# A change to a kernel

A Trainium2 kernel in raw Bass. Each change is traced through the code before it is run; then its result is given, and at the end why.

## The inputs

From the reference program:

~~~python
kernel_name = 'mk_gnn_resnorm_d2_gnn_r8_7307f8'
~~~

The reference program's inputs, by name, type and shape:

~~~text
x: float32 [12500, 160]
src: int32 [200000]
dst: int32 [200000]
edge_attr_16: float32 [200000, 16]
edge_attr_4: float32 [200000, 4]
node_vec1: float32 [12500, 1]
L0_gnn_gamma_s: float32 [64]
L0_gnn_beta_s: float32 [64]
L0_gnn_gamma_v: float32 [32]
L0_gnn_Ws_src: float32 [64, 64]
L0_gnn_Wv_src: float32 [32, 32]
L0_gnn_Ws_dst: float32 [64, 64]
L0_gnn_Wv_dst: float32 [32, 32]
L0_gnn_W_rbf: float32 [16, 224]
L0_gnn_W_alpha: float32 [96, 64]
L0_gnn_alpha_dot: float32 [1, 4, 16]
L0_gnn_Ws_val: float32 [96, 64]
L0_gnn_Wv_val: float32 [128, 32]
L0_gnn_Wg: float32 [64, 32]
L0_gnn_w2_ss: float32 [64]
L0_gnn_w2_sv: float32 [64]
L0_gnn_w2_vs: float32 [32]
L0_gnn_w2_vv0: float32 [32]
L0_gnn_w2_vv1: float32 [32]
L0_gnn_Ws_vlin: float32 [96, 64]
L0_gnn_Wv_vlin: float32 [128, 32]
L0_gnn_Wps: float32 [64, 64]
L0_gnn_Wpv: float32 [32, 32]
L1_gnn_Wfc1: float32 [16, 64]
L1_gnn_Wfc2: float32 [64, 192]
L1_gnn_Wsc0: float32 [64, 64]
L1_gnn_Wsc1: float32 [32, 32]
L1_gnn_Wl1_0: float32 [64, 64]
L1_gnn_Wl1_1: float32 [32, 32]
L1_gnn_Wl2_s: float32 [96, 64]
L1_gnn_Wl2_v: float32 [96, 32]
L1_gnn_Wa: float32 [96, 1]
~~~

## The kernel

This version passes the check below. Parts that the changes do not touch are left out, as marked.

~~~python
import math
from contextlib import ExitStack
import numpy as np
import concourse.bass as bass
from concourse import mybir
P = 128
TILES = 4
GROUP = TILES * P
RING = 4
CS, CV = 64, 32
D = CS + 3 * CV
HEADS, AS, AV = 4, 16, 8
HW = AS + 3 * AV
HROW = HEADS * (HW + 1)
WN = 2 * CS + 3 * CV
WE = 192
# ... lines 17 to 32 stand in the diff
ENGINE = mybir.EngineType
def wait(engine, sem, value):
    if not isinstance(value, int) or value > 0:
        engine.wait_ge(sem, value)
class Count:
    def __init__(self, sem, round_, per):
        self.sem, self.base, self.n = sem, round_ * per, 0
# ... lines 40 to 44 left out
    shape = list(ap.shape)
    shape.insert(axis, size)
    return ap.unsqueeze(axis).broadcast_to(shape)
def row(ap):
    return ap.partition_broadcast(P)
def numbers(nc, engine, row, at, high, low=0):
    _, values = nc.values_load_multi_w_load_instructions(
        row[0:1, bass.ds(at, RING)], engines=[engine], min_val=low, max_val=high,
        skip_runtime_bounds_check_because="the staircase makes the row from sorted targets within these bounds")
# ... lines 54 to 70 left out
def staircase(nc, name, first_dst, units, blocks, unit_row, slot_row, b128, keep, until_row, block_row, ident):
    steps = staircase_steps(units, blocks)
    chunks = first_dst.shape[1]
    halves = [(c, min(steps, c + 512)) for c in range(0, steps, 512)]
    with ExitStack() as ctx:
        def sb(n, shape, dt=F32):
            return ctx.enter_context(nc.sbuf_tensor(f"{name}_{n}", shape, dt))
# ... lines 78 to 81 left out
        idx = sb("idx", [P, chunks])
# ... lines 83 to 93 left out
        psum = [ctx.enter_context(nc.psum_tensor(f"{name}_ps{h}", [P, 512], F32)) for h in range(len(halves))]
        loaded = ctx.enter_context(nc.semaphore(f"{name}_loaded"))
# ... lines 96 to 124 left out
        def _(dve):
# ... lines 126 to 135 left out
            dve.wait_ge(done, d.up(nc.vector.tensor_tensor(corner[:], fb[:], idx[:], ALU.add)))
# ... lines 137 to 156 left out
            d.up(nc.vector.tensor_copy(slot_row[:], slot[:]))
            d.up(nc.vector.memset(block_row[:], 0))
# ... lines 159 to 186 stand in the diff
    with engine.Fori(1, chunks // 2) as j:
        for r in range(2):
            body(j * 2 + r, r, j)
def in_pairs_to_last(engine, chunks, body):
    for r in range(2):
        body(r, r, 0)
    with engine.Fori(1, chunks // 2 - 1) as j:
        for r in range(2):
# ... lines 195 to 215 stand in the diff
        xnorm = sb("xnorm", [P, 2, CHUNK, D])
        stat = sb("stat", [P, 2 * CHUNK])
# ... lines 218 to 223 left out
        o = sb("o", [P, 2, CHUNK, 2 * D])
        pt = [ctx.enter_context(nc.psum_tensor(f"t_pt{i}", [P, 512], F32)) for i in range(2)]
# ... lines 226 to 234 stand in the diff
        ROOT_AT = 4
        xv = xn.rearrange("(c b p) f -> c p b f", b=CHUNK, p=P)
# ... lines 237 to 250 stand in the diff
            sp.dma_start(gamma_s[:], row(w["gamma_s"])).then_inc(weights, 16)
            sp.dma_start(beta_s[:], row(w["beta_s"])).then_inc(weights, 16)
            sp.dma_start(gamma_v[:], row(w["gamma_v"])).then_inc(weights, 16)
            sp.wait_ge(zeroed, 4)
            for side, (ws, wv) in enumerate((("Ws_src", "Wv_src"), ("Ws_dst", "Wv_dst"))):
                at = side * D
                sp.dma_start(wa[0:CS, at:at + CS], w[ws]).then_inc(weights, 16)
                for comp in range(3):
                    to = at + CS + comp * CV
                    into = wa[CS + comp * CV:CS + (comp + 1) * CV, to:to + CV] if comp < 2 else wb[:, to:to + CV]
                    sp.dma_start(into, w[wv]).then_inc(weights, 16)
            def store(c, r):
                if isinstance(c, int) and c < 0:
                    return
# ... lines 265 to 313 stand in the diff
                if not isinstance(c, int) or c < chunks:
                    act.wait_ge(own, c * NORMED + SPREADS)
# ... lines 316 to 320 left out
            def body(c, r, j):
                for b in range(CHUNK):
                    n, slot = c * CHUNK + b, (b + r) % 2
                    if b < CHUNK - 1 or not isinstance(c, int) or c < chunks - 1:
                        copy(n + 1, 1 - slot)
                    if b == ROOT_AT:
                        roots(c + 1)
                    act.wait_ge(multiplied, n + 1)
                    if b == 0:
                        wait(act, stored[r], j * 32)
                    nc.scalar.activation(o[:, r, b, :], po[slot][:, 0:2 * D], ACT.Copy).then_inc(taken, 1)
# ... lines 332 to 335 left out
        def _(pe):
            pe.wait_ge(weights, 16 * n_weights)
# ... lines 338 to 343 left out
            def body(c, r, j):
                for b in range(CHUNK):
                    n, slot = c * CHUNK + b, (b + r) % 2
                    if b < CHUNK - 1:
                        turn(c, r, b + 1, 1 - slot)
                    elif not isinstance(c, int) or c < chunks - 1:
                        turn(c + 1, 1 - r, 0, 1 - slot)
                    pe.wait_ge(taken, copied(n))
                    into = po[slot][:, 0:2 * D].rearrange("p (s f) -> p s f", s=2)
                    nc.tensor.matmul(into[:, :, 0:P], xt[:, slot, 0:P], by_side(wa)[:, :, 0:P],
                                     start=True, stop=True)
                    nc.tensor.matmul(into[:, :, P:D], xt[0:CV, slot, P:2 * P], by_side(wb)[:, :, P:D],
                                     start=True, stop=True).then_inc(multiplied, 1)
# ... lines 357 to 359 left out
        def _(dve):
            for bank in pt:
                nc.vector.memset(bank[:, P:2 * P], 0.0).then_inc(zeroed, 1)
            dve.wait_ge(weights, 16 * n_weights)
            def body(c, r, j):
                s, v, rows = x[:, r, :, 0:CS], x[:, r, :, CS:D], xnorm[:, r]
                d = Count(own, c, NORMED)
                dve.wait_ge(loaded[r], (j + 1) * 16)
# ... lines 368 to 379 left out
                d.up(nc.vector.tensor_scalar(stat[:, 0:CHUNK], stat[:, 0:CHUNK], 1.0 / CS, EPS, ALU.mult, ALU.add))
                k = d.up(nc.vector.tensor_reduce(stat[:, CHUNK:], sq[:, :, CS:D], AX, ALU.add))
# ... lines 382 to 390 stand in the diff
                dve.wait_ge(own, k)
                d.up(nc.vector.tensor_tensor(xc[:], xc[:], bc(rinv[:, 0:CHUNK], 2, CS), ALU.mult))
                k = d.up(nc.vector.tensor_tensor(rows[:, :, CS:D], v, bc(rinv[:, CHUNK:], 2, 3 * CV), ALU.mult))
                dve.wait_ge(own, k)
                k = d.up(nc.vector.tensor_tensor(xc[:], xc[:], bc(gamma_s[:], 1, CHUNK), ALU.mult))
                for comp in range(3):
                    of_comp = rows[:, :, CS + comp * CV:CS + (comp + 1) * CV]
                    d.up(nc.vector.tensor_tensor(of_comp, of_comp, bc(gamma_v[:], 1, CHUNK), ALU.mult))
# ... lines 399 to 407 stand in the diff
    T = TILES
    HD = HEADS * AS
    with ExitStack() as ctx:
        def sb(n, shape, dt=F32):
            return ctx.enter_context(nc.sbuf_tensor(f"e_{n}", shape, dt))
        def psum(n, size=512):
# ... lines 414 to 421 stand in the diff
        dot = sb("dot", [CS, HEADS])
        w_gate = sb("w_gate", [MID, CV + HEADS])
        w_v1 = sb("w_v1", [P, 2 * CV])
        w_v2 = sb("w_v2", [P, 2 * CV])
        by_head_h1, by_head_h2 = sb("by_head_h1", [P, 2 * CV]), sb("by_head_h2", [MID, CV + HD])
# ... lines 427 to 429 left out
        w_hs = sb("w_hs", [P, HD + CV + HEADS])
        scale_1, scale_2 = sb("scale_1", [P, 1]), sb("scale_2", [MID, 1])
# ... lines 432 to 438 stand in the diff
        vy = sb("vy", [P, T, 3, CV])
# ... lines 440 to 444 left out
        hidden = sb("hidden", [P, 2, GROUP])
# ... lines 446 to 456 left out
        radial_w = ps_w[:].rearrange("p (t k) -> p t k", k=256)
# ... lines 458 to 464 left out
        ps_h = psum("ps_h", 1024)
# ... lines 466 to 468 left out
        weights, zeroed, scaled, setup, ones_set = (sem("weights"), sem("zeroed"), sem("scaled"), sem("setup"),
                                                    sem("ones_set"))
# ... lines 471 to 477 stand in the diff
        first = sem("first")
# ... lines 479 to 485 left out
        headed = sem("headed")
        kept = sem("kept")
        leaked = sem("leaked")
        scaled_v = sem("scaled_v")
        FIRST, SECOND, THIRD = 12, 9, 2
        MSG, VY, TURNED, DOT2, DOT3, CROSS3, DONE_S = 2, 3, 4, 5, 6, 8, 10
        MIXED, SUMMED, GV, VY_2, TURNED_2, DOT2_2 = 1, 2, 3, 4, 5, 6
        msg_v = msg[:, :, CS:D].rearrange("p t (x c) -> p t x c", x=3)
        m1_pairs = m1[:, :, MID + CS:MID + 2 * P].rearrange("p t (x k c) -> p t x k c", x=3, k=2)
        m2_pairs = m2[:, :, 0:6 * CV].rearrange("p t (x k c) -> p t x k c", x=3, k=2)
        W_SS, W_VS, W_SV, W_VV0, W_VV1 = 0, CS, MID, MID + CS, MID + CS + CV
# ... lines 497 to 500 left out
        def rounds(engine, body):
# ... lines 502 to 504 left out
            if last > 1:
                with engine.Fori(1, last) as i:
                    for r in range(RING):
                        body(i * RING + r, r, i)
            for r in range(RING):
# ... lines 510 to 523 stand in the diff
            (by_head_h1[0:CS, 0:CV], vlin[CS:P]), (by_head_h1[CS:P, CV:2 * CV], vlin[CS:P]),
            (by_head_h2[0:CS, 0:CV], vlin[CS:P]), (by_head_h2[CS:MID, CV:CV + HD], w["Ws_vlin"][CS:MID]),
            (by_head_hs[CS:P, 0:HD], w["Ws_vlin"][0:CS]), (by_head_hs[CS:P, HD:HD + CV], vlin[0:CS]),
# ... lines 527 to 532 stand in the diff
            rows = slice(hd * AS, (hd + 1) * AS)
            placements += [(dot[rows, hd:hd + 1], alpha_dot[hd]),
                           (w_hs[rows, HD + CV + hd:HD + CV + hd + 1], alpha_dot[hd])]
        block = ctx.enter_context(nc.Block())
        @block.sync
        def _(sp):
# ... lines 539 to 546 stand in the diff
                sp.dma_start(idx[:, r, :], idx_d[u]).then_inc(idx_in[r], 16)
                wait(sp, radial, u - (RING - 1))
                load_basis(sp, rbf[:, r, :], rbf_d, at, rbf_in[r])
            rounds(sp, load)
        @block.gpsimd
        def _(pool):
# ... lines 553 to 555 left out
            def gather(u, r, i):
# ... lines 557 to 559 left out
                wait(pool, first, (u - RING) * FIRST + MSG if not isinstance(u, int) or u >= RING else 0)
                pool.sem_inc(issued, 1)
# ... lines 562 to 568 left out
            def body(u, r, i):
                gather(u + 3, (r + 3) % RING, i + (r + 3) // RING)
# ... lines 571 to 575 left out
        def _(pe):
            pe.wait_ge(scaled, 1)
            nc.tensor.transpose(ps_t[0][0:CS, 0:MID], w_first[:, CS:2 * CS], ident[0:MID, 0:MID])
            nc.tensor.transpose(ps_t[0][0:CS, P:P + MID], w_first[:, 0:CS], ident[0:MID, 0:MID]).then_inc(setup, 1)
            pe.wait_ge(scaled, 2)
# ... lines 581 to 593 stand in the diff
                for t in range(T):
                    channels = rows(t).shape[1]
                    last = nc.tensor.transpose(ps_t[bank][0:channels, t * P:(t + 1) * P], rows(t), ident[:])
# ... lines 597 to 605 left out
            def first_layer(u):
                pe.wait_ge(taken, turn(u, False, 1))
                nc.tensor.matmul(ps_t[1][:], w_first[:], m1t[0:MID, 0, :], start=True, stop=True).then_inc(turned, 1)
# ... lines 609 to 646 left out
            def body(u, r, i):
                scalars(u)
                vectors(u)
                if present(u + 1):
                    radial_weights(u + 1, (r + 1) % RING, i + (r + 1) // RING)
                last_block(u)
                first_layer(u)
                values(u - 2)
                mix(u)
                second_blocks(u - 1)
                heads(u - 1, (r - 1) % 2)
# ... lines 658 to 664 left out
        def _(act):
            act.wait_ge(ones_set, 1)
            def rotations(r):
                vector = y[:, r, :, 1:4]
                lanes, tiles, components = vector.ap
                return bass.AP(vector.tensor, vector.offset, [lanes, tiles, [components[0], 3], components])
            def take(place, bank, into):
                act.wait_ge(turned, place)
                rows = into.shape[0]
                nc.scalar.activation(into, ps_t[bank][0:rows, :], ACT.Copy).then_inc(taken, 1)
# ... lines 675 to 696 left out
            def harmonics(u, r):
# ... lines 698 to 713 left out
            def second_with_y0(v, r):
# ... lines 715 to 719 left out
                for t in range(T):
                    into = m2[:, t, 0:6 * CV].rearrange("p (x k c) -> p x k c", x=3, k=2)
# ... lines 722 to 729 left out
            def store(v, slot):
# ... lines 731 to 733 left out
                act.dma_start(h_d[v], h_rows[:, slot].rearrange("p t k -> p (t k)")).then_inc(stored[slot], 16)
# ... lines 735 to 753 left out
            for slot in range(2):
                act.wait_ge(stored[slot], 16 * (groups // 2))
        @block.vector
        def _(dve):
            dve.wait_ge(weights, 16 * len(placements))
            by = lambda tile, factor: nc.vector.tensor_scalar(tile, tile, factor, None, ALU.mult)
            r2, r3 = 1.0 / math.sqrt(2.0), 1.0 / math.sqrt(3.0)
            for tile, factor in (
                    (w_rbf[:, W_VV0:W_VV0 + CV], r3), (w_rbf[:, W_VV1:WN], r2),
# ... lines 763 to 769 stand in the diff
            heads_inmost(w_hs[CS:P, 0:HD], by_head_hs[CS:P, 0:HD], scale_ss[CS:P, 0:1])
            heads_inmost(w_hs[CS:P, HD:HD + CV], by_head_hs[CS:P, HD:HD + CV], scale_sv[CS:P, 0:1])
            for x in range(2):
                part = slice(x * CV, (x + 1) * CV)
                heads_inmost(w_h1[:, part], by_head_h1[:, part], scale_1[:, 0:1])
            heads_inmost(w_h2[:, 0:CV], by_head_h2[:, 0:CV], scale_2[:, 0:1])
            heads_inmost(w_h2[:, CV:CV + HD], by_head_h2[:, CV:CV + HD], scale_2[:, 0:1]).then_inc(scaled, 1)
            dve.wait_ge(setup, 1)
            nc.vector.tensor_copy(w_val[:], ps_t[0][0:CS, 0:MID])
            nc.vector.tensor_copy(w_hid[:], ps_t[0][0:CS, P:P + MID]).then_inc(scaled, 1)
            dve.wait_ge(setup, 2)
            nc.vector.tensor_copy(w_gate[:, 0:CV], ps_t[1][0:MID, 0:CV])
            nc.vector.tensor_scalar(w_gate[:, CV:CV + HEADS], ps_t[1][0:MID, CV:CV + HEADS], 0.2, None,
                                    ALU.mult).then_inc(scaled, 1)
            mult = lambda out, a, b: nc.vector.tensor_tensor(out, a, b, ALU.mult)
            add = lambda out, a, b: nc.vector.tensor_tensor(out, a, b, ALU.add)
            subtract = lambda out, a, b: nc.vector.tensor_tensor(out, a, b, ALU.subtract)
# ... lines 787 to 921 left out
def softmax(nc, dst_windows, logits, ident, sums):
    tiles = logits.shape[1]
    parts = tiles // SEG_TILES
    edges_on = SEG_TILES * P
    with ExitStack() as ctx:
        def sb(n, shape, dt=F32):
            return ctx.enter_context(nc.sbuf_tensor(f"s_{n}", shape, dt))
        def sem(n):
            return ctx.enter_context(nc.semaphore(f"s_{n}"))
# ... lines 931 to 934 left out
        rows = sb("rows", [parts, HEADS, edges_on])
# ... lines 936 to 944 left out
        loaded, own, turned, taken, back, ended, expd = (sem("loaded"), sem("dve"), sem("turned"), sem("taken"),
                                                        sem("back"), sem("ended"), sem("exp"))
# ... lines 947 to 1055 left out
    T = TILES
# ... lines 1057 to 1059 left out
        def sb(n, shape, dt=F32):
            return ctx.enter_context(nc.sbuf_tensor(f"r_{n}", shape, dt))
        def sem(n):
            return ctx.enter_context(nc.semaphore(f"r_{n}"))
# ... lines 1064 to 1070 left out
        loaded = [sem(f"loaded{i}") for i in range(RING)]
# ... lines 1072 to 1074 left out
        def rounds(engine, body, size=steps):
# ... lines 1076 to 1083 left out
        def numbered_rounds(engine, load, body, size=steps):
# ... lines 1085 to 1156 left out
            def body(s, r, i, held):
                hots(s + EARLY, *ahead(r, i, EARLY))
                add(s - 1, (r - 1) % RING, held)
# ... lines 1160 to 1170 left out
            def body(s, r, i, given):
                pe.reg_alu(clamped[r], given, 0, ALU.max)
                unit = pe.snap(clamped[r], min_val=0, max_val=groups - 1)
                slot = pe.snap((unit % UNITS) * T)
                pe.wait_ge(weighed, unit + 1)
                pe.wait_ge(hot, s + 1)
                wait(pe, added, s - (RING - 1))
                for t in range(T):
                    last = nc.tensor.matmul(ps[r][:, 0:HROW + 1], onehot[:, r, t, :],
                                            h[:, bass.ds(slot + t, 1), :].rearrange("p a k -> p (a k)"),
                                            start=t == 0, stop=t == T - 1)
                last.then_inc(multiplied, 1)
# ... lines 1183 to 1206 left out
def middle(nc, xn, sums, factor_d, table, resid_d, idx_d, sources, sources_in, w, w1, ident):
    chunks = xn.shape[0] // P // CHUNK
    with ExitStack() as ctx:
        def sb(n, shape, dt=F32):
            return ctx.enter_context(nc.sbuf_tensor(f"m_{n}", shape, dt))
        def sem(n):
            return ctx.enter_context(nc.semaphore(f"m_{n}"))
        x, x1, proj = (sb(n, [P, 2, CHUNK, D]) for n in ("x", "x1", "proj"))
        z, zc, zq = (sb(n, [P, CHUNK, D]) for n in ("z", "zc", "zq"))
        rest = sb("rest", [P, 2, CHUNK, D + 1])
# ... lines 1217 to 1227 left out
        zeroed, weights, scaled, averaged, normed, completed = (
            sem(n) for n in ("zeroed", "weights", "scaled", "averaged", "normed", "completed"))
        rooted, turned, multiplied, taken = (sem(n) for n in ("rooted", "turned", "multiplied", "taken"))
        x_in, factor_in, stored = ([sem(f"{n}{r}") for r in range(2)] for n in ("x_in", "factor_in", "stored"))
# ... lines 1232 to 1237 left out
        placements = []
# ... lines 1239 to 1278 left out
            def body(c, r, j):
                load_x(c + 1, 1 - r)
                wait(sp, completed, (c - 1) * COMPLETE)
                if within(c - 2):
                    store(c - 2, r)
                sp.dma_start(factor[:, r], factor_d[c]).then_inc(factor_in[r], 16)
# ... lines 1285 to 1331 left out
            def body(c, r, j):
                averages(c, r)
                if within(c - 2):
                    rows(c - 2, r, j - 1, 1, ROOT_AT, c - 1)
# ... lines 1336 to 1373 left out
            def body(c, r, j):
                def next_average(slot):
                    turn_average(c + 1, 1 - r, 0, slot)
                def oldest_rows(slot):
                    turn_rows(chunks - 2, 0, 0, slot)
                if within(c - 2):
                    averages(c, r, lambda slot: turn_rows(c - 2, r, 0, slot))
                    rows(c - 2, r, 1, next_average if within(c + 1) else oldest_rows)
                else:
                    averages(c, r, next_average)
# ... lines 1384 to 1388 left out
        def _(dve):
# ... lines 1390 to 1395 left out
            def average(c, r, j):
# ... lines 1397 to 1407 left out
                for lo, size, at in (*((x * AV, AV, CS + x * CV) for x in range(3)), (3 * AV, AS, 0)):
                    into = agg[:, r, :, at:at + HEADS * size].rearrange("p b (h k) -> p b k h", h=HEADS)
# ... lines 1410 to 1435 left out
            def body(c, r, j):
                def next_average():
                    average(c + 1, 1 - r, j + r)
                if within(c - 1):
                    normalise(c - 1, 1 - r, j - 1 + r, next_average)
                else:
                    next_average()
                complete(c - 2, r)
# ... lines 1444 to 1448 left out
def edges1(nc, idx_d, y_d, rbf_d, table, unit_row, slot_row, b128, keep, until_row, sources, sources_in, w1, iota, room, sums_d, issued):
    steps = b128.shape[1]
    groups = idx_d.shape[0]
    T = TILES
    HALF = GROUP // 2
# ... lines 1454 to 1456 left out
    with ExitStack() as ctx:
        def sb(n, shape, dt=F32):
            return ctx.enter_context(nc.sbuf_tensor(f"f_{n}", shape, dt))
        def sem(n):
            return ctx.enter_context(nc.semaphore(f"f_{n}"))
        def ring_sem(n, size):
            return [sem(f"{n}{r}") for r in range(size)]
        free = room[:].rearrange("p a b -> p (a b)")
        def of_room(at, *shape):
            part = free[:, at:at + math.prod(shape)]
            names = "xyz"[:len(shape)]
            return part.rearrange(f"p ({' '.join(names)}) -> p {' '.join(names)}", **dict(zip(names, shape)))
        W0, W2, W1, W3 = 0, CS, CS + CV, 2 * CS + CV
        turn_row = sb("turn_row", [1, steps], I32)
        unit_back = sb("unit_back", [1, steps], I32)
# ... lines 1472 to 1481 stand in the diff
        dot = sb("dot", [P, T, CV])
# ... lines 1483 to 1486 left out
        onehot = of_room(RING * T * ACC1, RING, T, P)
# ... lines 1488 to 1499 stand in the diff
            sem(n) for n in ("hid", "silu", "radial", "weighted", "product", "hot", "multiplied", "added", "copied",
# ... lines 1501 to 1503 left out
        def rounds(engine, body, size=steps):
# ... lines 1505 to 1512 left out
        def numbered_rounds(engine, load, body, size=steps):
# ... lines 1514 to 1524 left out
        def present(s):
            return not isinstance(s, int) or 0 <= s < steps
        def ahead(r, i, by):
            return (r + by) % RING, i + (r + by) // RING
# ... lines 1529 to 1541 stand in the diff
            def body(s, r, i, unit):
                at = sp.snap(unit * GROUP)
                wait(sp, hid, s - (RING - 1))
                load_basis(sp, rbf[:, r, :], rbf_d, at, rbf_in[r])
                wait(sp, weighted, s - (RING - 1))
                sp.dma_start(y[:, r], y_d[unit]).then_inc(attrs_in[r], 16)
                wait(sp, near, (s - (RING - 1)) * 2)
                sp.dma_start(dst[:, r, :], idx_d[unit][:, T:2 * T]).then_inc(attrs_in[r], 16)
            numbered_rounds(sp, units, body)
        @block.gpsimd
        def _(pool):
            pool.wait_ge(sources_in, 16)
            def tell(r, part):
                pool.wait_ge(gathered[r], (part + 1) * 16 * T)
                pool.sem_inc(landed, 1)
            def copy(u, place):
                nc.gpsimd.tensor_copy(src[:, place, :],
                                      sources[:, bass.ds((groups - RING - u) * T, RING * T)]).then_inc(copied, 1)
            def fetch(part, place, first, last=False):
                u = part * RING
                if not first:
# ... lines 1563 to 1565 left out
                    pool.sem_inc(issued, 1)
                pool.wait_ge(copied, part + 1)
                pool.sem_inc(issued, 1)
                for r in range(RING):
                    for t in range(T):
                        at = (RING - 1 - r) * T + t
# ... lines 1572 to 1590 left out
            for part in range(turns * PARTS, parts):
                fetch(part, part % PARTS, False, part == parts - 1)
            tell(RING - 1, parts - 1)
# ... lines 1594 to 1608 stand in the diff
                    return
                pe.wait_ge(silu, s + 1)
                wait(pe, product, (s - 1) * PRODUCT)
                for n in range(T // 2):
                    for half in range(2):
                        t = half * 2 + n
                        rows = slice(half * CS, (half + 1) * CS)
# ... lines 1616 to 1628 left out
            def body(s, r, i):
                hidden_layer(s + AHEAD + 1, *ahead(r, i, AHEAD + 1))
                radial_weights(s + AHEAD, *ahead(r, i, AHEAD))
                sums(s, r, i)
# ... lines 1633 to 1638 left out
        def _(act):
            def activate(s, r, i):
                if not present(s):
# ... lines 1642 to 1648 stand in the diff
                    return
# ... lines 1650 to 1675 left out
            def store(s, r, slot):
# ... lines 1677 to 1679 left out
                act.dma_start(sums_d[slot], acc[:, r, :]).then_inc(stored[r], 16)
            def body(s, r, i, slot):
                activate(s + AHEAD + 1, *ahead(r, i, AHEAD + 1))
                take_weights(s + AHEAD, *ahead(r, i, AHEAD))
                hots(s + 2, *ahead(r, i, 2))
                store(s - RING, r, slot)
# ... lines 1686 to 1696 left out
            for r in range(RING):
                act.wait_ge(stored[r], 16 * (steps // RING))
        @block.vector
        def _(dve):
# ... lines 1701 to 1705 left out
            round_(nc.vector.tensor_copy(keep_back[:, 1:steps], keep[:, :0:-1]))
# ... lines 1707 to 1717 stand in the diff
                d = Count(product, s, PRODUCT)
                w = of_tiles[r % 2]
                turn = dve.value_load(turn_row[0:1, bass.ds(s, 1)], min_val=0, max_val=groups - 1)
# ... lines 1721 to 1755 left out
            def body(s, r, i):
                products(s, r, i, lambda: add(s - 2, *ahead(r, i, -2)))
# ... lines 1758 to 1761 left out
def final(nc, sums_d, factor_d, resid_d, out, w1, ident):
    blocks = resid_d.shape[0] // P
    chunks = blocks // CHUNK
    PARTS = ACC1 // P
    with ExitStack() as ctx:
        def sb(n, shape, dt=F32):
            return ctx.enter_context(nc.sbuf_tensor(f"l_{n}", shape, dt))
        def sem(n):
            return ctx.enter_context(nc.semaphore(f"l_{n}"))
        sums = sb("sums", [P, 2, CHUNK, ACC1])
# ... lines 1772 to 1781 left out
        po = [ctx.enter_context(nc.psum_tensor(f"l_po{i}", [P, 512], F32)) for i in range(2)]
        zeroed, weights, shared, finished, rooted, turned, multiplied, taken = (
            sem(n) for n in ("zeroed", "weights", "shared", "finished", "rooted", "turned", "multiplied", "taken"))
        sums_in, rest_in, stored = ([sem(f"{n}{r}") for r in range(2)] for n in ("sums_in", "rest_in", "stored"))
# ... lines 1786 to 1797 left out
        placements = []
# ... lines 1799 to 1820 left out
            def body(c, r, j):
                wait(sp, turned, (c - 1) * CHUNK)
                sp.dma_start(sums[:, r], sv[c]).then_inc(sums_in[r], 16)
                if not isinstance(c, int) or c >= 2:
                    sp.wait_ge(finished, (c - 2) * FINISH + ADDED)
                sp.dma_start(resid[:, r], rv[c]).then_inc(rest_in[r], 16)
                sp.dma_start(factor[:, r], factor_d[c]).then_inc(rest_in[r], 16)
                wait(sp, finished, (c - 1) * FINISH)
                store(c - 2, r)
# ... lines 1830 to 1854 left out
            def body(c, r, j):
                for b in range(CHUNK):
                    slot = (b + r) % 2
                    if b < CHUNK - 1:
                        turn(c, r, j, b + 1, 1 - slot)
                    elif not isinstance(c, int) or c < chunks - 1:
                        turn(c + 1, 1 - r, j + r, 0, 1 - slot)
                    product(c * CHUNK + b, slot)
# ... lines 1863 to 1874 left out
            def body(c, r, j):
                for b in range(CHUNK):
                    n, slot = c * CHUNK + b, (b + r) % 2
                    if b < CHUNK - 1 or not isinstance(c, int) or c < chunks - 1:
                        copy(n + 1, 1 - slot)
                    if b == ROOT_AT:
                        roots(c - 1)
                    act.wait_ge(multiplied, n + 1)
                    if b == 0:
                        act.wait_ge(shared, (c + 1) * SHARE)
                        wait(act, finished, (c - 1) * FINISH)
                    nc.scalar.activation(conv[:, r, b, :], po[slot][:, 0:1 + D], ACT.Copy,
                                         scale=share[:, r, b:b + 1]).then_inc(taken, 1)
# ... lines 1888 to 1891 left out
        def _(dve):
# ... lines 1893 to 1901 left out
            def finish(c, r, j):
# ... lines 1903 to 1915 left out
                wait(dve, stored[r], j * 16)
                norm_steps(nc, dve, d, z[:], zc[:], zq[:], stat, root[:], rinv[:], rooted, c, o[:, r])
                assert d.n == FINISH
            def body(c, r, j):
                shares(c, r, j)
                finish(c - 1, 1 - r, j if r else j - 1)
            in_pairs(dve, chunks, body)
            finish(chunks - 1, 1, chunks // 2 - 1)
def message_passing(nc, xn, idx, harmonics, rbf, dst_windows, dst_tiles, first_dst, factor, w, w1, out):
    padded, groups = xn.shape[0], idx.shape[0]
    blocks = padded // P
    tiles = groups * TILES
    def dram(name, shape):
        return nc.dram_tensor(name, shape, F32, kind="Internal").ap()
    table_src, table_dst = dram("table_src", [padded, D]), dram("table_dst", [padded, D])
# ... lines 1931 to 1943 stand in the diff
                ctx.enter_context(nc.sbuf_tensor("b128", [P, steps], F32)),
                ctx.enter_context(nc.sbuf_tensor("keep", [P, steps], F32)))
        until_row = ctx.enter_context(nc.sbuf_tensor("until_row", [1, first_dst.shape[1] * P], I32))
        block_row = ctx.enter_context(nc.sbuf_tensor("block_row", [1, steps + RING], I32))
        staircase(nc, "walk", first_dst, groups, blocks, *rows, until_row, block_row, ident)
        unit_row, slot_row, b128, keep = rows
# ... lines 1950 to 1962 stand in the diff
_W1 = ["Wfc1", "Wfc2", "Wsc0", "Wsc1", "Wl1_0", "Wl1_1", "Wl2_s", "Wl2_v", "Wa"]
# ... lines 1964 to 1968 left out
    def pad(a, size, fill=0):
# ... lines 1970 to 1987 left out
        "idx": np.concatenate([tiled(s, TILES), tiled(d, TILES)], 2),
        "harmonics": tiled(y[:, [0, 1, 2, 3, 1, 2]], TILES),
# ... lines 1990 to 1995 left out
def kernel(**inputs):
# ... lines 1997 to 2003 left out
    def given(name, a):
        a = np.ascontiguousarray(a)
        arrays[name] = a
        return nc.dram_tensor(name, a.shape, _mybir.dt.from_np(a.dtype), kind="ExternalInput").ap()
    laid = [given(name, a) for name, a in _layout(*graph).items()]
    w = {k: given("w0_" + k, inputs["L0_gnn_" + k]) for k in _W0}
    w1 = {k: given("w1_" + k, inputs["L1_gnn_" + k]) for k in _W1}
# ... lines 2011 to 2015 left out
~~~

## The check

Each version is built for the chip and then run in the instruction-level simulator with its race detector on. The run must end, and the outputs must be finite and agree with the reference within bounds. A version can fail by a data race, a semaphore race, a deadlock, NaN or inf, wrong values, a read of memory that it has not written, or a refusal by the build. The simulator fills memory that was never written with NaN and refuses most reads of bytes that still belong to an earlier tile. The race detector takes semaphore waits and drains, with what follows from them, as order. Queue order serves between TensorE's matmuls and transposes, except in the row-tile case below; on another engine it does not order a compute instruction's write after an earlier compute instruction's read, whatever the distance. It also counts as data races, when nothing orders them, two engines on one PSUM bank and 32-partition quadrant, reads included; two matmuls from different row tiles of one tiling mode into one bank and quadrant; and two Pool instructions in which different Q7 cores both read or both write the same 16 partitions, the cores being counted from each operand's start partition. A wait on an engine's compute instruction covers its earlier compute instructions. Most reads of SBUF or PSUM bytes last written under another tensor's name are refused, padding included.

## Change 1, to the kernel above

~~~diff
--- before.py
+++ after.py
@@ -17,16 +17,14 @@
 SPARE = 2 * RING
 SEG_TILES = 16
 CHUNK = 7
-PAIRS = ((0, 0), (1, 0), (2, 0), (0, 1), (1, 1), (0, 2))
-PARTS_OF_PAIRS = (3, 2, 1)
-BASIS = 16 * len(PAIRS)
+LANES = 32
+BASES = 16
 MID = CS + CV
 ACC1 = 4 * MID
 EPS = 1e-5
 FAR = 1.0e38
 F32 = mybir.dt.float32
 I32 = mybir.dt.int32
-BF16 = mybir.dt.bfloat16
 ALU = mybir.AluOpType
 ACT = mybir.ActivationFunctionType
 AX = mybir.AxisListType.X
@@ -159,28 +157,10 @@
             dve.wait_ge(done, d.base + d.n)
             k = d.up(nc.vector.tensor_copy(block_row[:, 1:steps + 1], b[0:1, :]))
             dve.wait_ge(done, k)
-def split_weight(nc, dve, whole, rest, parts, parted):
-    take = lambda k, source: nc.vector.tensor_copy(parts[:, k, :], source).then_inc(parted, 1)
-    leave = lambda k, source: nc.vector.tensor_tensor(rest, source, parts[:, k, :], ALU.subtract).then_inc(parted, 1)
-    take(0, whole)
-    dve.wait_ge(parted, 1)
-    leave(0, whole)
-    dve.wait_ge(parted, 2)
-    take(1, rest)
-    dve.wait_ge(parted, 3)
-    leave(1, rest)
-    dve.wait_ge(parted, 4)
-    take(2, rest)
-def load_basis(engine, into, basis_d, at, sem):
-    row = 0
-    for parts in PARTS_OF_PAIRS:
-        rows = 16 * parts
-        engine.dma_start(into[row:row + rows, :], basis_d[0:rows, bass.ds(at, GROUP)]).then_inc(sem, 16)
-        row += rows
-def stack_weight(engine, parts, stacked, sem):
-    n = parts.shape[0]
-    for g, (_, part) in enumerate(PAIRS):
-        engine.dma_start(stacked[g * n:(g + 1) * n, :], parts[:, part, :]).then_inc(sem, 16)
+def load_basis(engine, into, rbf_d, at, sem):
+    size = into.shape[1]
+    for k in range(GROUP // size):
+        engine.dma_start(into[k * LANES:k * LANES + BASES, :], rbf_d[:, bass.ds(at + k * size, size)]).then_inc(sem, 16)
 def in_pairs(engine, chunks, body):
     for r in range(2):
         body(r, r, 0)
@@ -195,21 +175,14 @@
             body(j * 2 + r, r, j)
     for r in range(2):
         body(chunks - 2 + r, r, chunks // 2 - 1)
-def prepare(nc, rbf_d, basis_d, xn, table_src, table_dst, w, ident, issued):
+def prepare(nc, xn, table_src, table_dst, w, ident):
     blocks = xn.shape[0] // P
     chunks = blocks // CHUNK
-    bases = rbf_d.shape[0]
-    lines = P // bases
-    whole = rbf_d.rearrange("k (a n) -> (k a) n", a=lines)
-    size = whole.shape[1] // chunks
-    assert size * chunks == whole.shape[1]
     with ExitStack() as ctx:
         def sb(n, shape, dt=F32):
             return ctx.enter_context(nc.sbuf_tensor(f"t_{n}", shape, dt))
         def sem(n):
             return ctx.enter_context(nc.semaphore(f"t_{n}"))
-        piece, remain = sb("piece", [P, 2, size]), sb("remain", [P, 2, size])
-        part = sb("part", [P, 2, 3, size], BF16)
         x = sb("x", [P, 2, CHUNK, D])
         xc = sb("xc", [P, CHUNK, CS])
         sq = sb("sq", [P, CHUNK, D])
@@ -226,9 +199,7 @@
         po = [ctx.enter_context(nc.psum_tensor(f"t_po{i}", [P, 512], F32)) for i in range(2)]
         zeroed, weights, own, rooted = sem("zeroed"), sem("weights"), sem("dve"), sem("rooted")
         turned, multiplied, taken = sem("turned"), sem("multiplied"), sem("taken")
-        rounded, left = sem("rounded"), sem("left")
-        loaded, stored, piece_in, parts_out = ([sem(f"{n}{r}") for r in range(2)]
-                                               for n in ("loaded", "stored", "piece_in", "parts_out"))
+        loaded, stored = ([sem(f"{n}{r}") for r in range(2)] for n in ("loaded", "stored"))
         n_weights = 3 + 2 * 4
         NORMED = 17
         SPREADS = 9
@@ -237,14 +208,10 @@
         sv = table_src.rearrange("(c b p) f -> c p b f", b=CHUNK, p=P)
         dv = table_dst.rearrange("(c b p) f -> c p b f", b=CHUNK, p=P)
         by_side = lambda tile: tile[:].rearrange("k (s f) -> k s f", s=2)
-        def column(engine, c):
-            return c * size if isinstance(c, int) else engine.snap(c * size)
         def copied(n):
             return 1 if isinstance(n, int) and n == 0 else n * 2
         def moved(n):
             return n * 2 + (3 if not isinstance(n, int) or n < blocks - 1 else 2)
-        def parted(c):
-            return 1 if isinstance(c, int) and c == 0 else c * 3
         block = ctx.enter_context(nc.Block())
         @block.sync
         def _(sp):
@@ -265,49 +232,19 @@
                 sp.wait_ge(taken, moved(c * CHUNK + CHUNK - 1))
                 sp.dma_start(sv[c], o[:, r, :, 0:D]).then_inc(stored[r], 16)
                 sp.dma_start(dv[c], o[:, r, :, D:2 * D]).then_inc(stored[r], 16)
-            def store_parts(c, r, at):
-                if isinstance(c, int) and c < 0:
-                    return
-                sp.wait_ge(rounded, c * 3 + (4 if not isinstance(c, int) or c < chunks - 1 else 3))
-                sp.sem_inc(issued, 1)
-                for k in range(3):
-                    rows = basis_d[k * bases:(k + 1) * bases, :].rearrange("k (a n) -> (k a) n", a=lines)
-                    sp.dma_start(rows[:, bass.ds(at, size)], part[:, r, k, :]).then_inc(parts_out[r], 16)
             def body(c, r, j):
-                at, at_last = column(sp, c), column(sp, c - 1)
                 wait(sp, own, (c - 1) * NORMED)
                 sp.dma_start(x[:, r], xv[c]).then_inc(loaded[r], 16)
-                wait(sp, left, (c - 2) * 2 + 1)
-                sp.dma_start(piece[:, r, :], whole[:, bass.ds(at, size)]).then_inc(piece_in[r], 16)
-                store_parts(c - 1, 1 - r, at_last)
                 store(c - 2, r)
             in_pairs(sp, chunks, body)
-            store_parts(chunks - 1, 1, column(sp, chunks - 1))
             store(chunks - 2, 0)
             store(chunks - 1, 1)
             for r in range(2):
                 sp.wait_ge(stored[r], 32 * (chunks // 2))
-                sp.wait_ge(parts_out[r], 48 * (chunks // 2))
         @block.gpsimd
         def _(pool):
             nc.gpsimd.memset(wa[:], 0.0).then_inc(zeroed, 1)
             nc.gpsimd.memset(wb[:], 0.0).then_inc(zeroed, 1)
-            def whole_part(c, r, j):
-                pool.wait_ge(piece_in[r], (j + 1) * 16)
-                wait(pool, parts_out[r], j * 48)
-                pool.sem_inc(issued, 1)
-                nc.gpsimd.tensor_copy(part[:, r, 0, :], piece[:, r, :]).then_inc(rounded, 1)
-            def remaining_part(c, r, k):
-                pool.wait_ge(left, c * 2 + k)
-                pool.sem_inc(issued, 1)
-                nc.gpsimd.tensor_copy(part[:, r, k, :], remain[:, r, :]).then_inc(rounded, 1)
-            def body(c, r, j):
-                remaining_part(c, r, 1)
-                if not isinstance(c, int) or c < chunks - 1:
-                    whole_part(c + 1, 1 - r, j + r)
-                remaining_part(c, r, 2)
-            whole_part(0, 0, 0)
-            in_pairs_to_last(pool, chunks, body)
         @block.scalar
         def _(act):
             def roots(c):
@@ -382,9 +319,6 @@
                 dve.wait_ge(own, k)
                 k = d.up(nc.vector.tensor_scalar(stat[:, CHUNK:], stat[:, CHUNK:], 1.0 / CV, EPS, ALU.mult, ALU.add))
                 assert d.n == SPREADS
-                dve.wait_ge(rounded, parted(c))
-                nc.vector.tensor_tensor(remain[:, r, :], piece[:, r, :], part[:, r, 0, :],
-                                        ALU.subtract).then_inc(left, 1)
                 dve.wait_ge(rooted, c + 1)
                 k = d.up(nc.vector.reciprocal(rinv[:], root[:]))
                 wait(dve, turned, (c - 1) * CHUNK)
@@ -399,9 +333,6 @@
                 dve.wait_ge(own, k)
                 d.up(nc.vector.tensor_tensor(rows[:, :, 0:CS], xc[:], bc(beta_s[:], 1, CHUNK), ALU.add))
                 assert d.n == NORMED
-                dve.wait_ge(rounded, c * 3 + 2)
-                nc.vector.tensor_tensor(remain[:, r, :], remain[:, r, :], part[:, r, 1, :],
-                                        ALU.subtract).then_inc(left, 1)
             in_pairs(dve, chunks, body)
 def edges(nc, idx_d, y_d, rbf_d, table_src, table_dst, h_d, w, ident, logits, issued):
     groups = idx_d.shape[0]
@@ -414,8 +345,8 @@
             return ctx.enter_context(nc.psum_tensor(f"e_{n}", [P, size], F32))
         def sem(n):
             return ctx.enter_context(nc.semaphore(f"e_{n}"))
-        w_rbf, rest_rbf = sb("w_rbf", [16, WN]), sb("rest_rbf", [16, WN])
-        parts_rbf, stack_rbf = sb("parts_rbf", [16, 3, WN], BF16), sb("stack_rbf", [BASIS, WN], BF16)
+        HALF = GROUP // 2
+        w_rbf = sb("w_rbf", [2 * LANES, WN])
         w_first = sb("w_first", [MID, 2 * CS])
         w_val, w_hid = sb("w_val", [CS, MID]), sb("w_hid", [CS, MID])
         w_g = sb("w_g", [CS, CV])
@@ -432,7 +363,7 @@
         scale_ss, scale_sv = sb("scale_ss", [P, 1]), sb("scale_sv", [P, 1])
         idx = sb("idx", [P, RING, 2 * T], I32)
         y = sb("y", [P, RING, T, 6])
-        rbf = sb("rbf", [BASIS, RING, GROUP], BF16)
+        rbf = sb("rbf", [2 * LANES, RING, HALF])
         g_src = sb("g_src", [P, RING, T, D])
         g_dst = sb("g_dst", [P, RING, T, D])
         msg = sb("msg", [P, T, D])
@@ -471,7 +402,6 @@
         idx_in, y_in, rbf_in, gathered = ([sem(f"{n}{r}") for r in range(RING)]
                                           for n in ("idx_in", "y_in", "rbf_in", "gathered"))
         stored = [sem(f"stored{r}") for r in range(2)]
-        parted, stacked = sem("parted"), sem("stacked")
         factored = sem("factored")
         weighted = sem("weighted")
         radial = sem("radial")
@@ -510,14 +440,12 @@
                 body(last * RING + r, r, last)
         def present(u):
             return not isinstance(u, int) or 0 <= u < groups
-        block_wise = (w_v1, w_v2, by_head_h1, by_head_h2, w_hs, dot)
+        block_wise = (w_rbf, w_v1, w_v2, by_head_h1, by_head_h2, w_hs, dot)
         column = lambda v: v.rearrange("(p a) -> p a", a=1)
         alpha_dot = w["alpha_dot"].rearrange("a h k -> h k a")
         val, vlin = w["Wv_val"], w["Wv_vlin"]
         placements = [
-            (w_rbf[:, W_SS:W_SS + CS], w["W_rbf"][:, 0:CS]), (w_rbf[:, W_SV:W_SV + CS], w["W_rbf"][:, CS:2 * CS]),
-            (w_rbf[:, W_VS:W_VS + CV], w["W_rbf"][:, 2 * CS:2 * CS + CV]),
-            (w_rbf[:, W_VV0:WN], w["W_rbf"][:, 2 * CS + CV:WN]), (w_first[:, 0:CS], w["W_alpha"]), (w_first[:, CS:2 * CS], w["Ws_val"]),
+            (w_first[:, 0:CS], w["W_alpha"]), (w_first[:, CS:2 * CS], w["Ws_val"]),
             (w_g[:], w["Wg"]),
             (w_v1[0:CS, 0:CV], val[0:CS]), (w_v1[CS:P, CV:2 * CV], val[CS:P]),
             (w_v2[0:CS, 0:CV], val[CS:P]), (w_v2[CS:P, CV:2 * CV], val[CS:P]),
@@ -527,6 +455,11 @@
             (scale_ss[CS:P], column(w["w2_ss"])), (scale_sv[CS:P], column(w["w2_sv"])),
             (scale_2[CS:MID], column(w["w2_vv0"])),
         ]
+        for half in range(2):
+            lanes = slice(half * LANES, half * LANES + BASES)
+            placements += [(w_rbf[lanes, to:to + n], w["W_rbf"][:, at:at + n])
+                           for to, at, n in ((W_SS, 0, CS), (W_SV, CS, CS), (W_VS, 2 * CS, CV),
+                                             (W_VV0, 2 * CS + CV, 2 * CV))]
         for tile, at in ((scale_1, 0), (scale_1, CS), (scale_2, 0)):
             placements += [(tile[at:at + CV], column(w["w2_vs"])), (tile[at + CV:at + CS], column(w["w2_vv1"]))]
         for hd in range(HEADS):
@@ -539,8 +472,6 @@
             sp.wait_ge(zeroed, len(block_wise))
             for to, source in placements:
                 sp.dma_start(to, source).then_inc(weights, 16)
-            sp.wait_ge(parted, 5)
-            stack_weight(sp, parts_rbf, stack_rbf, stacked)
             def load(u, r, i):
                 at = u * GROUP if isinstance(u, int) else sp.snap(u * GROUP)
                 wait(sp, gathered[r], i * 32 * T)
@@ -581,13 +512,14 @@
             nc.tensor.matmul(ps_t[1][0:MID, 0:CV], w_val[:], w_g[:], start=True, stop=True)
             nc.tensor.matmul(ps_t[1][0:MID, CV:CV + HEADS], w_hid[:], dot[:], start=True, stop=True).then_inc(setup, 1)
             pe.wait_ge(scaled, 3)
-            pe.wait_ge(stacked, 16 * len(PAIRS))
             def radial_weights(u, r, i):
-                pe.wait_ge(rbf_in[r], (i + 1) * 16 * len(PARTS_OF_PAIRS))
+                pe.wait_ge(rbf_in[r], (i + 1) * 32)
                 wait(pe, first, u * FIRST)
-                for t in range(T):
-                    last = nc.tensor.matmul(radial_w[:, t, 0:WN],
-                                            rbf[:, r, t * P:(t + 1) * P], stack_rbf[:], start=True, stop=True)
+                for n in range(T // 2):
+                    for half in range(2):
+                        lanes = slice(half * LANES, half * LANES + BASES)
+                        last = nc.tensor.matmul(radial_w[:, half * 2 + n, 0:WN], rbf[lanes, r, n * P:(n + 1) * P],
+                                                w_rbf[lanes, :], start=True, stop=True)
                 last.then_inc(radial, 1)
             def turn_block(place, bank, rows):
                 wait(pe, taken, place - 2)
@@ -763,7 +695,6 @@
                     (scale_1[CV:CS], r2), (scale_1[MID:P], r2), (scale_2[CV:CS], r2), (scale_2[CS:MID], r3)):
                 by(tile, factor).then_inc(factored, 1)
             dve.wait_ge(factored, 6)
-            split_weight(nc, dve, w_rbf[:], rest_rbf[:], parts_rbf, parted)
             def heads_inmost(into, source, factor):
                 return nc.vector.tensor_scalar(into.rearrange("p (k h) -> p h k", h=HEADS),
                                                source.rearrange("p (h k) -> p h k", h=HEADS), factor, None, ALU.mult)
@@ -1472,10 +1403,9 @@
         slot_back = sb("slot_back", [1, steps], I32)
         until_back = sb("until_back", list(until_row.shape), I32)
         turned_round = sem("turned_round")
-        w_1, rest_1, w_2 = sb("w_1", [16, CS]), sb("rest_1", [16, CS]), sb("w_2", [P, WE])
-        parts_1, stack_1 = sb("parts_1", [16, 3, CS], BF16), sb("stack_1", [BASIS, CS], BF16)
+        w_1, w_2 = sb("w_1", [P, CS]), sb("w_2", [P, WE])
         src, dst = sb("src", [P, PARTS, RING * T], I32), sb("dst", [P, RING, T], I32)
-        y, rbf = sb("y", [P, RING, T, 6]), sb("rbf", [BASIS, RING, GROUP], BF16)
+        y, rbf = sb("y", [P, RING, T, 6]), sb("rbf", [P, RING, P])
         rows_of_units = sb("e", [P, UNITS * T, D])
         hidden = sb("hidden", [P, 2, HALF])
         ey = sb("ey", [P, T, 3, CV])
@@ -1488,12 +1418,13 @@
         b128_back = of_room(RING * T * (ACC1 + P) + 2 * T * P + RING * ACC1, steps)
         keep_back = of_room(RING * T * (ACC1 + P) + 2 * T * P + RING * ACC1 + steps, steps)
         acc = of_room(RING * T * (ACC1 + P) + 2 * T * P, RING, ACC1)
-        ps_h = [ctx.enter_context(nc.psum_tensor(f"f_ps_h{i}", [P, 512], F32)) for i in range(2)]
+        ps_h = ctx.enter_context(nc.psum_tensor("f_ps_h", [P, 1024], F32))
+        inner = ps_h[:].rearrange("p (n k) -> p n k", n=2)[:, :, 0:P]
         ps_w = [ctx.enter_context(nc.psum_tensor(f"f_ps_w{i}", [P, 1024], F32)) for i in range(2)]
         of_tiles = [ps[:].rearrange("p (t k) -> p t k", t=T) for ps in ps_w]
         y_of_tiles = [ps[:, :, WE:WE + 3] for ps in of_tiles]
         ps_a = [ctx.enter_context(nc.psum_tensor(f"f_ps_a{i}", [P, 512], F32)) for i in range(2)]
-        weights, scaled, parted, stacked = sem("weights"), sem("scaled"), sem("parted"), sem("stacked")
+        weights, scaled = sem("weights"), sem("scaled")
         attrs_in, rbf_in, stored = (ring_sem(n, RING) for n in ("attrs_in", "rbf_in", "stored"))
         gathered = ring_sem("gathered", RING)
         hid, silu, radial, weighted, product, hot, multiplied, added, copied, landed = (
@@ -1529,13 +1460,12 @@
         block = ctx.enter_context(nc.Block())
         @block.sync
         def _(sp):
-            sp.dma_start(w_1[:], w1["Wfc1"]).then_inc(weights, 16)
+            for t in range(T):
+                sp.dma_start(w_1[t * LANES:t * LANES + BASES], w1["Wfc1"]).then_inc(weights, 16)
             for half in range(2):
                 into = w_2[half * CS:(half + 1) * CS]
                 for at, source, n in ((W0, 0, CS), (W2, 2 * CS, CV), (W1, CS, CS), (W3, 2 * CS + CV, CV)):
                     sp.dma_start(into[:, at:at + n], w1["Wfc2"][:, source:source + n]).then_inc(weights, 16)
-            sp.wait_ge(parted, 5)
-            stack_weight(sp, parts_1, stack_1, stacked)
             sp.wait_ge(turned_round, 6)
             def units(s):
                 return numbers(nc, ENGINE.SP, unit_back, s, groups - 1)
@@ -1594,15 +1524,16 @@
         @block.tensor
         def _(pe):
             pe.wait_ge(scaled, 1)
-            pe.wait_ge(stacked, 16 * len(PAIRS))
             def hidden_layer(s, r, i):
                 if not present(s):
                     return
-                pe.wait_ge(rbf_in[r], (i + 1) * 16 * len(PARTS_OF_PAIRS))
-                wait(pe, silu, s - 1)
-                for half in range(2):
-                    last = nc.tensor.matmul(ps_h[r % 2][half * CS:(half + 1) * CS, 0:HALF], stack_1[:],
-                                            rbf[:, r, half * HALF:(half + 1) * HALF], start=True, stop=True)
+                pe.wait_ge(rbf_in[r], (i + 1) * 16 * T)
+                wait(pe, silu, s)
+                for t in range(T):
+                    half, n = divmod(t, 2)
+                    lanes = slice(t * LANES, t * LANES + BASES)
+                    last = nc.tensor.matmul(inner[half * CS:(half + 1) * CS, n, :], w_1[lanes, :], rbf[lanes, r, :],
+                                            start=True, stop=True)
                 last.then_inc(hid, 1)
             def radial_weights(s, r, i):
                 if not present(s):
@@ -1642,7 +1573,7 @@
                     return
                 act.wait_ge(hid, s + 1)
                 wait(act, radial, s - 1)
-                nc.scalar.activation(hidden[:, r % 2, :], ps_h[r % 2][:, 0:HALF], ACT.Silu,
+                nc.scalar.activation(hidden[:, r % 2, :].rearrange("p (n k) -> p n k", n=2), inner, ACT.Silu,
                                      scale=1.0 / math.sqrt(16.0)).then_inc(silu, 1)
             def take_weights(s, r, i):
                 if not present(s):
@@ -1707,11 +1638,10 @@
             round_(nc.vector.tensor_scalar(until_back[:, 0:groups - 1], until_row[:, groups - 2::-1], -1.0, float(steps),
                                            ALU.mult, ALU.add))
             dve.wait_ge(turned_round, 6)
-            dve.wait_ge(weights, 16 * 9)
+            dve.wait_ge(weights, 16 * (T + 8))
             nc.vector.tensor_scalar(w_2[:, 0:W3], w_2[:, 0:W3], 1.0 / math.sqrt(CS), None, ALU.mult)
             nc.vector.tensor_scalar(w_2[:, W3:WE], w_2[:, W3:WE], 1.0 / math.sqrt(3.0 * CS), None,
                                     ALU.mult).then_inc(scaled, 1)
-            split_weight(nc, dve, w_1[:], rest_1[:], parts_1, parted)
             mult = lambda out, a, b: nc.vector.tensor_tensor(out, a, b, ALU.mult)
             plus = lambda out, a, b: nc.vector.tensor_tensor(out, a, b, ALU.add)
             def products(s, r, i, between):
@@ -1931,13 +1861,12 @@
     h = dram("edge_values", [groups, P, TILES * (HROW + 1)])
     sums1 = dram("sums1", [blocks + SPARE, P, ACC1])
     table1, resid = dram("table1", [padded, D]), dram("resid", [padded, D + 1])
-    basis = nc.dram_tensor("basis", [48, rbf.shape[1]], BF16, kind="Internal").ap()
     with ExitStack() as ctx:
         ident = ctx.enter_context(nc.sbuf_tensor("ident", [P, P], F32))
         iota = ctx.enter_context(nc.sbuf_tensor("iota", [P, P], F32))
         issued = ctx.enter_context(nc.semaphore("issued"))
         constants(nc, ident, iota)
-        prepare(nc, rbf, basis, xn, table_src, table_dst, w, ident, issued)
+        prepare(nc, xn, table_src, table_dst, w, ident)
         steps = staircase_steps(groups, blocks)
         rows = (ctx.enter_context(nc.sbuf_tensor("unit_row", [1, steps], I32)),
                 ctx.enter_context(nc.sbuf_tensor("slot_row", [1, steps], I32)),
@@ -1950,13 +1879,13 @@
         sums0 = ctx.enter_context(nc.sbuf_tensor("sums0", [P, blocks + RING, HROW + 1], F32))
         with ExitStack() as inner:
             logits = inner.enter_context(nc.sbuf_tensor("logits", [P, tiles, HEADS], F32))
-            edges(nc, idx, harmonics, basis, table_src, table_dst, h, w, ident, logits, issued)
+            edges(nc, idx, harmonics, rbf, table_src, table_dst, h, w, ident, logits, issued)
             softmax(nc, dst_windows, logits, ident, sums0)
             reduce_values(nc, h, unit_row, b128, until_row, block_row, dst_tiles, logits, sums0, blocks, iota)
         sources = ctx.enter_context(nc.sbuf_tensor("sources", [P, tiles], I32))
         sources_in = ctx.enter_context(nc.semaphore("sources_in"))
         middle(nc, xn, sums0, factor, table1, resid, idx, sources, sources_in, w, w1, ident)
-        edges1(nc, idx, harmonics, basis, table1, *rows, until_row, sources, sources_in, w1, iota, sums0, sums1, issued)
+        edges1(nc, idx, harmonics, rbf, table1, *rows, until_row, sources, sources_in, w1, iota, sums0, sums1, issued)
         final(nc, sums1, factor, resid, out, w1, ident)
 _W0 = ["gamma_s", "beta_s", "gamma_v", "Ws_src", "Wv_src", "Ws_dst", "Wv_dst", "W_rbf", "W_alpha", "alpha_dot",
        "Ws_val", "Wv_val", "Wg", "w2_ss", "w2_sv", "w2_vs", "w2_vv0", "w2_vv1", "Ws_vlin", "Wv_vlin", "Wps", "Wpv"]
~~~

### Trace

1. Hunks in order.
 - Constants: `PAIRS`, `BASIS`, `BF16` go; `LANES = 32`, `BASES = 16` come.
 - `split_weight`, `stack_weight` go; `load_basis` now issues `GROUP // size` DMAs into partitions k*32..k*32+15.
 - `prepare`: the basis splitting goes (`piece`, `remain`, `part`, semaphores `rounded`, `left`, `piece_in`, `parts_out`), with its SP, Pool and DVE parts.
 - `edges`: `w_rbf` becomes [64, 224] and joins `block_wise`; `rbf` becomes fp32 [64, 4, 256]; placements, the wait on `rbf_in` and the radial matmuls change; `parted` and `stacked` go.
 - `edges1`: `w_1` [128, 64]; `rbf` fp32 [128, 4, 128]; `ps_h` one two-bank tensor, single-buffered, with view `inner`; the waits on `weights`, `rbf_in` and `silu` change.
 - `message_passing`: `basis` goes and `rbf` is passed.

2. `prepare` on DVE: does a removed wait leave something unordered? `dve.wait_ge(rounded, parted(c))` used to imply the previous chunk's last subtract, hence every earlier DVE operation. It stood after SPREADS. What follows it now: `reciprocal(rinv[:], root[:])` waits `rooted, c + 1`. The old readers of `rinv` (the `xc` multiply and the `rows` multiply) were followed in their own chunk by `dve.wait_ge(own, k)` on the later of the two, so that write is ordered. The write of `rows` has `wait(dve, turned, (c - 1) * CHUNK)` for its slot of two chunks ago. The last read of `xc` in a chunk is the `beta_s` add; the next write of `xc` lies in lines 368 to 379 or nearby, before the removed wait's place, so that wait never protected it. `NORMED` counts only `d.up`, and neither removed subtract used `d.up`. Settled.

3. `prepare` on SP: `wait(sp, own, (c - 1) * NORMED)` precedes the load of `x[:, r]`. For c=2 it is 17, chunk 0 complete; for c=3, 34. `store(c - 2, r)` returns for c=0 and 1; the tail stores chunks-2 and chunks-1; the end waits 32*(chunks//2) per slot, two stores of 16 each. No printed line waits on `parts_out`, `rounded` or `left` any longer, and nothing incremented them outside the removed blocks. `issued` loses increments from SP and Pool; no printed line waits on it, and the left-out lines cannot be judged.

4. `edges` weights: who writes `w_rbf` before DVE's scaling reads `w_rbf[:, W_VV0:W_VV0 + CV]` on all 64 partitions? Partitions 0-15 and 32-47 come from placements: columns 0..63 from W_rbf 0, 96..159 from 64, 64..95 from 128, 160..223 from 160, so all 224 are filled. Partitions 16-31 and 48-63 rely on the zeroing of `block_wise`; SP waits `zeroed, len(block_wise)`, now 7. The memset loop itself is in left-out lines, but its count follows the tuple. DVE waits `16 * len(placements)`, computed after the loop that appends, so the eight new entries count.

5. Does PE see scaled weights? The six `by` operations increment `factored`; `dve.wait_ge(factored, 6)` stays; the later `heads_inmost(...).then_inc(scaled, 1)` is issued after that wait, and PE waits `scaled` 1, 2 and 3. The removed `stacked` wait is therefore not needed for `w_rbf`; the columns only DMAs wrote are ordered through `weights` in the same chain.

6. `edges` radial: `load_basis` gets into = [64, 256], so k=0,1, two DMAs, 32 per trip; `pe.wait_ge(rbf_in[r], (i + 1) * 32)` gives 32, 64 and so on. Slot reuse: at u=4 the wait is `radial` 1, meaning unit 0 is done. Half 0 holds edges 0-255 (tiles 0,1), half 1 tiles 2,3; `half * 2 + n` with columns n*128 agrees.

7. Row tiles in `edges`: half 0 starts at partition 0, half 1 at 32, so two row tiles in 32-row mode. `radial_w` has k=256 fp32, 1 KiB a tile: t=0,1 in bank 0, t=2,3 in bank 1. Half 0 writes only t=0,1 and half 1 only t=2,3, on every unit. No bank and quadrant is met by two row tiles. Each matmul has `start=True, stop=True`; t=1's clearing of bits in bank 0 leaves t=0's data, as the Trainium skill's PSUM page says only bits are cleared. The increment on the last matmul covers the earlier ones, since matmuls complete in program order by the TensorE page.

8. `edges1` load: into = [128, 128], four DMAs, 64 per trip, against `(i + 1) * 16 * T` = 64. Largest column: (groups-1)*512 + 384 + 128 = groups*512, in bounds. `rbf_d` has 16 rows in fp32: the old code copied it by plain DMA into fp32 `piece` and wrote three stacks of `bases` rows into a 48-row `basis`. Reuse: `wait(sp, hid, s - 3)`, at s=4 `hid` 1, so unit 0's matmuls have read the slot.

9. `w_1`: four DMAs plus eight for `w_2` make 12, and DVE waits `16 * (T + 8)` = 192. DVE then increments `scaled` and PE waits on it, so `w_1` is ordered too. Rows 16-31 of each 32 are unwritten, but the operands are `w_1[lanes, :]` and `rbf[lanes, r, :]` with 16 partitions. Nothing else printed reads them.

10. Hidden layer, banks: `inner` splits 1024 into n=2 of 512, one bank each. t=0: rows at 0, partitions 0-63, bank 0. t=1: rows at 32, partitions 0-63, bank 1. t=2: rows at 64, partitions 64-127, bank 0. t=3: rows at 96, partitions 64-127, bank 1. Do two row tiles share a bank? Yes, t=0 with t=2 and t=1 with t=3, but in quadrants 0,1 against 2,3, while the check's rule is one bank and quadrant. Every unit repeats this mapping, so no later unit mixes them either. Starts 0/32/64/96 for rows and 0/64 for output are allowed by the TensorE page. Shapes: [16,64] and [16,128] into [64,128].

11. Single-buffered `ps_h`: PE writes unit s after `wait(pe, silu, s)`, when ACT has read unit s-1; ACT reads after `hid, s + 1`. s=0 has no wait, s=1 waits 1, the last waits steps-1. Bank sharing between ACT and PE is closed both ways.

12. Does the tighter wait make a cycle? In `body`, `hidden_layer(u)` waits `silu` u and the next call, `radial_weights(u - 1)`, also waits `silu` u. Silu of unit u-1 needs `hid` u, already issued, and `radial` u-2, issued in an earlier body. On ACT it comes first in its body, after `take_weights` of unit u-3, whose `radial` PE issued two bodies back. No cycle appears. The prologue is in left-out lines, and its order cannot be checked.

13. Layout of `hidden`: free index n*128+e, partitions half*64, the same edge half*256+n*128+e as before, matching `t = half * 2 + n`. ACT's out and in are both [128,2,128]; reading two PSUM banks in one instruction is allowed by the advanced-details page. WAR on `hidden` keeps `wait(act, radial, s - 1)`.

14. Space: `rbf` in `edges` stays 4096 B a partition; in `edges1` it falls to 2048; PSUM stays at two banks for `ps_h`. Other tensors are removed.

15. Weighing: no fault found. Riskiest is the sharing of `ps_h` banks by four row tiles with one buffer, closed by `half` choosing disjoint quadrants and by `wait(pe, silu, s)`. What remains is the left-out memset loop and prologue. A pass is forecast.

Verdict before the run: it passes the check (chance of passing: 84 in 100).

### Result

The version passed the check. It also gave the right result on a Trainium2 chip.

## Why change 1 passed

A near version failed with a data race:

~~~text
PsumBankConflict: PSUM bank conflict (core 0): PE WRITE(e_ps_w) and the earlier PE WRITE(e_ps_w) both use PSUM bank 0, partitions 0-31, and nothing orders them: the earlier instruction is PE instruction #405 and engine PE is only synchronized with PE instructions through #404. PSUM collision: two Tensor Engine matmuls from different row tiles (stationary operands at SBUF partitions 0 and 32, tiling mode 32x128) write the same PSUM bank quadrant (partitions 0-127 and 0-127) without ordering. The PE array runs different row tiles of one tiling mode concurrently; on trn2 this is NRT error 1004 (PSUM_COLLISION) at 4 or more fp32 columns per matmul and silently wrong sums at 1-2 columns.
[cut]
~~~

From that version to this one (the hunks that bear on the fault; 3 others are left out):

~~~diff
--- before.py
+++ after.py
@@ -362,5 +364,5 @@
         idx = sb("idx", [P, RING, 2 * T], I32)
         y = sb("y", [P, RING, T, 6])
-        rbf = sb("rbf", [P, RING, P])
+        rbf = sb("rbf", [2 * LANES, RING, HALF])
         g_src = sb("g_src", [P, RING, T, D])
         g_dst = sb("g_dst", [P, RING, T, D])
@@ -416,5 +418,4 @@
         leaked = sem("leaked")
         scaled_v = sem("scaled_v")
-        ORDER = (0, 2, 1, 3)
         FIRST, SECOND, THIRD = 12, 9, 2
         MSG, VY, TURNED, DOT2, DOT3, CROSS3, DONE_S = 2, 3, 4, 5, 6, 8, 10
@@ -513,10 +514,11 @@
             pe.wait_ge(scaled, 3)
             def radial_weights(u, r, i):
-                pe.wait_ge(rbf_in[r], (i + 1) * 16 * T)
+                pe.wait_ge(rbf_in[r], (i + 1) * 32)
                 wait(pe, first, u * FIRST)
-                for t in ORDER:
-                    lanes = slice(t * LANES, t * LANES + BASES)
-                    last = nc.tensor.matmul(radial_w[:, t, 0:WN], rbf[lanes, r, :], w_rbf[lanes, :],
-                                            start=True, stop=True)
+                for n in range(T // 2):
+                    for half in range(2):
+                        lanes = slice(half * LANES, half * LANES + BASES)
+                        last = nc.tensor.matmul(radial_w[:, half * 2 + n, 0:WN], rbf[lanes, r, n * P:(n + 1) * P],
+                                                w_rbf[lanes, :], start=True, stop=True)
                 last.then_inc(radial, 1)
             def turn_block(place, bank, rows):
~~~

The break came closest in `radial_weights` of `edges`. `radial_w` gives each tile 256 fp32 columns, 1 KiB, so tiles 0 and 1 lie in bank 0 and tiles 2 and 3 in bank 1, each output covering partitions 0-127.

The near version ran `for t in ORDER` with `lanes = slice(t * LANES, t * LANES + BASES)`. Tile 0 used row tile 0 and tile 1 row tile 32, both writing bank 0. `ORDER` put tile 2 between them, but spacing in the queue is no order between row tiles. The message names this: stationary operands at partitions 0 and 32, `e_ps_w`, bank 0, partitions 0-31. Which loop trip it met is not named.

Here `lanes = slice(half * LANES, half * LANES + BASES)` with output `radial_w[:, half * 2 + n, 0:WN]` ties the row tile to the bank: row tile 0 writes only bank 0, row tile 32 only bank 1, on every unit. `rbf` as `[2 * LANES, RING, HALF]` holds two tiles per lane group, which makes that possible.

The rule, two row tiles not into one bank and quadrant unordered, comes from the message and the Trainium skill's PSUM page. In `edges1`, `inner` lets row tiles share a bank, but only in disjoint quadrants.

The trace in hindsight. Step 7 decided it: it places tiles 0 and 1 in bank 0 under half 0 and tiles 2 and 3 in bank 1 under half 1, exactly what the near version lacked. Step 10 does the same for `ps_h` by quadrant. One sentence of step 2 is false: the removed `dve.wait_ge(rounded, parted(c))` did not imply the previous chunk's last subtract. At `c * 3` it is met by `whole_part(c)`, which Pool issued before `remaining_part(c - 1, r, 2)`, so it implied only the previous chunk's first subtract and what DVE did before that. The removed wait thus ordered less than step 2 says, and its conclusion stands on the `own` and `turned` waits that it goes on to name. 

Step 15 ranks `ps_h` as the riskiest place; the near run broke in `e_ps_w`, which step 7 had closed.

Steps 2, 3, 4 and 12 leaned on left-out lines: the next write of `xc`, waits on `issued`, the memset loop for `w_rbf`, and the prologue in `edges1`. The pass settles these doubts for the simulator's check, and the chip run gave the right result.

To carry over. When a change packs small-K matmuls into several row tiles, list for each matmul its row start, PSUM bank and output quadrants, and check that no two row tiles of one tiling mode meet in one bank and quadrant without a wait or an explicit drain; interleaving them in the queue does not count.
